# A change to a kernel

A Trainium2 kernel in Tile for eight cores. Each change is traced through the code before it is run; then its result is given, and at the end why.

## The inputs

From the reference program:

~~~python
kernel_name = 'mk_audio_tower_d1_tok_audfeat768_r4_4eade9'
~~~

The reference program's inputs, by name, type and shape, before any split over the cores:

~~~text
x: bfloat16 [128, 125, 192]
L0_tok_gamma: bfloat16 [192]
L0_tok_beta: bfloat16 [192]
L0_tok_w: bfloat16 [192]
L0_tok_b: bfloat16 [1]
L0_attn_w_qkv: bfloat16 [192, 2304]
L0_attn_w_out: bfloat16 [768, 192]
L0_attn_b_out: bfloat16 [192]
L0_ffn_shared_gate: bfloat16 [192, 384]
L0_ffn_shared_up: bfloat16 [192, 384]
L0_ffn_shared_down: bfloat16 [384, 192]
L0_ffn_routed_gate: bfloat16 [3, 192, 384]
L0_ffn_routed_up: bfloat16 [3, 192, 384]
L0_ffn_routed_down: bfloat16 [3, 384, 192]
L0_ffn_router_w: bfloat16 [192, 3]
L0_ffn_routing_bias: bfloat16 [3]
~~~

## The kernel

This version passes the check below. Lines that stand in the diff are not repeated here, as marked.

~~~python
import numpy as np
import ml_dtypes
from contextlib import ExitStack
import concourse.bass as bass
import concourse.tile as tile
from concourse import mybir
BF = mybir.dt.bfloat16
F32 = mybir.dt.float32
ACT = mybir.ActivationFunctionType
ALU = mybir.AluOpType
AX = mybir.AxisListType
ET = mybir.EngineType
NB, NT, KP, D = 16, 125, 87, 192
H, DH, E, I = 12, 64, 3, 384
HP = H // 2
INNER = H * DH
GB = 4
NG = NB // GB
GT = GB * KP
# ... lines 20 to 30 stand in the diff
    nc = tc.nc
    out = outs[0]
    x = ins["x"]
    ident_np = np.eye(128, dtype=np.float32).astype(ml_dtypes.bfloat16)
    iota_np = np.broadcast_to(np.arange(KP, dtype=np.float32), (128, KP)).astype(ml_dtypes.bfloat16)
    cb_np = np.concatenate([ident_np, iota_np], axis=1)
    tri_np = np.where(np.arange(NT)[None, :] < np.arange(128)[:, None], -1e-30, 0.0).astype(np.float32)
    cb_d = nc.inline_tensor(np.ascontiguousarray(cb_np), name="cbf")
    tri_d = nc.inline_tensor(tri_np, name="ctri")
# ... lines 40 to 53 stand in the diff
        x_sb = cp.tile([128, NB, D], BF, name="x_sb")
        gb = cp.tile([128, 3, D], BF, name="gb")
        b0 = cp.tile([128, 1], BF, name="b0")
        xv = x[:, :, :].rearrange("b n d -> n b d")
        def load_x(g):
            dma(out=x_sb[:NT, g * GB:(g + 1) * GB, :], in_=xv[:, g * GB:(g + 1) * GB, :])
        load_x(0)
        dma(out=gb[:, 0, :], in_=ins["L0_tok_gamma"][:].partition_broadcast(128))
        dma(out=gb[:, 1, :], in_=ins["L0_tok_w"][:].partition_broadcast(128))
        dma(out=cb[:, :], in_=cb_d[:, :])
        dma(out=tri[:, :], in_=tri_d[:, :])
        dma(out=gb[:, 2, :], in_=ins["L0_tok_beta"][:].partition_broadcast(128))
        dma(out=b0[:, :], in_=ins["L0_tok_b"][:].partition_broadcast(128))
        wqkv = cp.tile([128, 2, 3 * INNER], BF, name="wqkv")
        dma(out=wqkv[:, 0, :], in_=ins["L0_attn_w_qkv"][0:128, :])
        dma(out=wqkv[64:128, 1, :], in_=ins["L0_attn_w_qkv"][128:192, :])
        load_x(1)
        load_x(2)
        load_x(3)
# ... lines 73 to 80 stand in the diff
        dma(out=rw[0:64, 1, :], in_=rwd[128:192, :])
        dma(out=rw[64:128, 1, :], in_=rwd[0:64, :])
        dma(out=rw[:, 2, :], in_=rwd[64:192, :])
        rb = cp.tile([128, E], BF, name="rb")
        dma(out=rb[:, :], in_=ins["L0_ffn_routing_bias"][:].partition_broadcast(128))
        wgu = cp.tile([128, 2, 2, 4, I], BF, name="wgu")
        for j, nm in enumerate(("gate", "up")):
            s = ins["L0_ffn_shared_" + nm]
            r = ins["L0_ffn_routed_" + nm]
            dma(out=wgu[:, 0, j, 0, :], in_=s[0:128, :])
            dma(out=wgu[0:64, 1, j, 0, :], in_=s[128:192, :])
            dma(out=wgu[:, 0, j, 1:4, :], in_=r[:, 0:128, :].rearrange("e k i -> k e i"))
            dma(out=wgu[0:64, 1, j, 1:4, :], in_=r[:, 128:192, :].rearrange("e k i -> k e i"))
        wd = cp.tile([128, 4, 3, D], BF, name="wd")
# ... lines 95 to 112 stand in the diff
        bsum = cp.tile([128, 1], F32, name="bsum")
        csum = cp.tile([128, 1], F32, name="csum")
        STT(out=gw[:], in0=gb[:, 0, :], scalar=1.0, in1=gb[:, 1, :], op0=ALU.mult, op1=ALU.mult, accum_out=gsum[:])
        xn = cp.tile([128, NB, D], BF, name="xn")
# ... lines 117 to 144 stand in the diff
            if g == 0:
# ... lines 146 to 169 stand in the diff
            s3 = G[g]["s3"]
# ... lines 171 to 322 stand in the diff
            nc.vector.reciprocal(out=r[:n, 0], in_=r[:n, 1])
            nc.vector.tensor_reduce(out=m[:n, 0], in_=r[:n, 0], axis=AX.X, op=ALU.min)
            TT(out=r[:n, 1], in0=r[:n, 0], in1=m[:n, 0].to_broadcast([n, NCH, E]), op=ALU.not_equal)
            TT(out=m[:n, 1], in0=r[:n, 1, :, 1:2], in1=r[:n, 1, :, 2:3], op=ALU.mult)
            kp = r[:n, 2]
            TS(out=kp[:, :, 0:1], in0=m[:n, 1], scalar1=-1.0, scalar2=1.0, op0=ALU.mult, op1=ALU.add)
            STT(out=kp[:, :, 1:2], in0=m[:n, 1], scalar=1.0, in1=r[:n, 1, :, 2:3], op0=ALU.add, op1=ALU.subtract)
            nc.vector.tensor_copy(out=kp[:, :, 2:3], in_=r[:n, 1, :, 2:3])
            TT(out=r[:n, 1], in0=kp, in1=r[:n, 0], op=ALU.mult)
            nc.vector.tensor_reduce(out=m[:n, 0], in_=r[:n, 1], axis=AX.X, op=ALU.add)
            nc.vector.reciprocal(out=m[:n, 1], in_=m[:n, 0])
            G[g]["cw"] = cw = wk.tile([128, NCH, E], F32, name="cw")
            TT(out=cw[:n], in0=r[:n, 1], in1=m[:n, 1].to_broadcast([n, NCH, E]), op=ALU.mult)
        def gu_units(g):
# ... lines 337 to 377 stand in the diff
            for i, f in enumerate(a):
                f()
                while j < nb and (j + 1) * na <= (i + 1) * nb:
                    b[j]()
# ... lines 382 to 387 stand in the diff
        sel_a(1)
        q0 = qkv_units(0)
        for f in q0[:8]:
            f()
        sel_b(1)
# ... lines 393 to 421 stand in the diff
~~~

## The check

Each version is built for the chip and then run in the instruction-level simulator with its race detector on. The run must end, and the outputs must be finite and agree with the reference within bounds. A version can fail by a data race, a semaphore race, a deadlock, NaN or inf, wrong values, a read of memory that it has not written, or a refusal by the build. The simulator fills memory that was never written with NaN and refuses most reads of bytes that still belong to an earlier tile. Tile gives a tile its slot at its first write; tiles of one tag take their slots in the order in which the code first writes them, while other ready work may be reordered; a deadlock over slots is found when the kernel is built.

## Change 1, to the kernel above

~~~diff
--- before.py
+++ after.py
@@ -20,11 +20,8 @@
 CH = 116
 NCH = GT // CH
 EPS = 1e-5
-NBLK = HP * GB
-UB = 5
-NU = (NBLK + UB - 1) // UB
-TAB_A = "natural_log_exp_and_others"
-TAB_B = "silu_and_others"
+BIG = 1e26
+TAB = "exp_and_others"
 def input_shard_spec():
     return {"x": (("core_a", "core_b", "hbm"), None, None)}
 def kernel(tc, ins, outs):
@@ -40,14 +37,14 @@
     with ExitStack() as es:
         cp = es.enter_context(tc.sbuf_pool(name="const", bufs=1))
         wk = es.enter_context(tc.sbuf_pool(name="work", bufs=2))
-        pp = es.enter_context(tc.psum_pool(name="ps", bufs=4))
+        pp = es.enter_context(tc.psum_pool(name="ps", bufs=8))
         es.enter_context(tc.manual_schedule(engines={ET.PE, ET.Activation}))
         TT = nc.vector.tensor_tensor
         STT = nc.vector.scalar_tensor_tensor
         TS = nc.vector.tensor_scalar
         MM = nc.tensor.matmul
         def ps(dtype=F32):
-            return pp.tile([128, 2, 512 if dtype == F32 else 1024], dtype, name="ps2", tag="ps2")
+            return pp.tile([128, 512 if dtype == F32 else 1024], dtype, name="bank", tag="bank")
         dma = nc.sync.dma_start
         cb = cp.tile([128, 128 + KP], BF, name="cb")
         tri = cp.tile([128, NT], F32, name="tri")
@@ -73,8 +70,8 @@
         ident = cb[:, 0:128]
         iota = cb[:, 128:128 + KP]
         dma(out=x_sb[NT:NT + 1, :, :], in_=ins["L0_attn_b_out"][:].partition_broadcast(NB).unsqueeze(0))
-        wout = cp.tile([128, HP, D], BF, name="wout")
-        dma(out=wout[:, :, :], in_=ins["L0_attn_w_out"][:, :].rearrange("(a p) d -> p a d", p=128))
+        wo = cp.tile([128, HP, D], BF, name="wo")
+        dma(out=wo[:, :, :], in_=ins["L0_attn_w_out"][:, :].rearrange("(a p) d -> p a d", p=128))
         rw = cp.tile([128, 3, E], BF, name="rw")
         rwd = ins["L0_ffn_router_w"]
         dma(out=rw[:, 0, :], in_=rwd[0:128, :])
@@ -95,18 +92,26 @@
         dma(out=wd[:, 0, :, :], in_=ins["L0_ffn_shared_down"][:, :].rearrange("(a p) d -> p a d", p=128))
         dma(out=wd[:, 1:4, :, :].rearrange("p e a d -> p (e a) d"),
             in_=ins["L0_ffn_routed_down"][:, :, :].rearrange("e (a p) d -> p (e a) d", p=128))
-        ones = cp.tile([128, 64], BF, name="ones")
-        epst = cp.tile([128, 1], F32, name="epst")
+        ones = cp.tile([128, 1], BF, name="ones")
         P = cp.tile([128, NB, 2 * CH + KP], BF, name="P")
+        V1 = [cp.tile([128, GB, H, DH + 1], BF, name=f"V{i}") for i in range(2)]
+        zz = cp.tile([128, NB, 2, H], F32, name="zz")
+        fl = cp.tile([128, 1], F32, name="fl")
+        mhalf = cp.tile([128, GB], F32, name="mhalf")
+        nc.gpsimd.memset(mhalf[:, :], -0.5)
         nc.gpsimd.memset(P[96:128, 0:GB, CH:CH + KP], 1.0)
         nc.gpsimd.memset(wqkv[0:64, 1, :].bitcast(F32), 0.0)
+        nc.gpsimd.memset(V1[0][:, :, :, DH:], 1.0)
+        nc.gpsimd.memset(V1[1][:, :, :, DH:], 1.0)
         nc.gpsimd.memset(ones[:, :], 1.0)
-        nc.gpsimd.memset(epst[:, :], EPS)
+        nc.gpsimd.memset(fl[:, :], 0.0)
         nc.gpsimd.memset(P[96:128, GB:, CH:CH + KP], 1.0)
         nc.gpsimd.memset(P[:, :, 0:CH], 0.0)
         nc.gpsimd.memset(P[:, :, CH + KP:], 0.0)
         nc.gpsimd.memset(wgu[64:128, 1, :, :, :].bitcast(F32), 0.0)
-        nc.scalar.preload_act_table_set(TAB_A)
+        nc.gpsimd.tensor_scalar(out=wd[:].rearrange("p e a d -> p (e a d)"), in0=wd[:].rearrange("p e a d -> p (e a d)"),
+                                scalar1=0.5, scalar2=None, op0=ALU.mult)
+        nc.scalar.preload_act_table_set(TAB)
         gw = cp.tile([128, D], F32, name="gw")
         junk = cp.tile([128, D], F32, name="junk")
         gsum = cp.tile([128, 1], F32, name="gsum")
@@ -117,28 +122,23 @@
         rank = cp.tile([128, NB], F32, name="rank")
         sc = cp.tile([128, NB], F32, name="sc")
         rstd = cp.tile([128, NB], F32, name="rstd")
-        nmr = cp.tile([128, NB], F32, name="nmr")
+        mv = cp.tile([128, NB, 2], F32, name="mv")
         G = [dict() for _ in range(NG)]
-        def moments(t, st, n):
-            me, mo, ce, co = st[:n, :, 1], st[:n, :, 4], st[:n, :, 2], st[:n, :, 5]
-            TT(out=t[:n, 0], in0=me, in1=mo, op=ALU.add)
-            TT(out=t[:n, 1], in0=me, in1=mo, op=ALU.subtract)
-            TT(out=t[:n, 2], in0=ce, in1=co, op=ALU.add)
-            TT(out=t[:n, 1], in0=t[:n, 1], in1=t[:n, 1], op=ALU.mult)
-            STT(out=t[:n, 3], in0=t[:n, 1], scalar=D / 4.0, in1=t[:n, 2], op0=ALU.mult, op1=ALU.add)
+        def rsqrt(o, var, tmp):
+            nc.gpsimd.tensor_scalar(out=tmp, in0=var, scalar1=EPS, scalar2=None, op0=ALU.add)
+            nc.gpsimd.tensor_tensor(out=o, in0=tmp, in1=mhalf[:o.shape[0], 0:o.shape[1]], op=ALU.pow)
         def sel_a(g):
             bs = range(g * GB, (g + 1) * GB)
             gs = slice(g * GB, (g + 1) * GB)
             n = NT
             dot = wk.tile([128, GB], F32, name="dot")
             st = wk.tile([128, GB, 6], F32, name="st")
+            t = wk.tile([128, 6, GB], F32, name="tsm")
             for i, b in enumerate(bs):
                 nc.vector.bn_stats(out=st[:n, i, :], in_=x_sb[:n, b, :])
-            t = wk.tile([128, 10, GB], F32, name="tsm")
-            moments(t, st, n)
-            TS(out=t[:n, 4], in0=t[:n, 3], scalar1=1.0 / D, scalar2=EPS, op0=ALU.mult, op1=ALU.add)
-            nc.scalar.activation(out=t[:n, 5], in_=t[:n, 4], func=ACT.Ln)
-            nc.scalar.activation(out=t[:n, 6], in_=t[:n, 5], func=ACT.Exp, scale=-0.5)
+                nc.vector.bn_aggr(out=mv[:n, b, :], in_=st[:n, i, :])
+            mean, var = mv[:n, gs, 0], mv[:n, gs, 1]
+            rsqrt(t[:n, 0], var, t[:n, 5])
             for i, b in enumerate(bs):
                 STT(out=junk[:n], in0=x_sb[:n, b, :], scalar=1.0, in1=gw[:n], op0=ALU.mult, op1=ALU.mult,
                     accum_out=dot[:n, i:i + 1])
@@ -146,24 +146,23 @@
                 STT(out=junk[:], in0=gb[:, 2, :], scalar=1.0, in1=gb[:, 1, :], op0=ALU.mult, op1=ALU.mult,
                     accum_out=bsum[:])
                 TT(out=csum[:], in0=bsum[:], in1=b0[:], op=ALU.add)
-            TT(out=t[:n, 7], in0=t[:n, 6], in1=t[:n, 6], op=ALU.mult)
-            TT(out=t[:n, 7], in0=t[:n, 7], in1=t[:n, 4], op=ALU.mult)
-            TS(out=t[:n, 7], in0=t[:n, 7], scalar1=-0.5, scalar2=1.5, op0=ALU.mult, op1=ALU.add)
-            TT(out=rstd[:n, gs], in0=t[:n, 6], in1=t[:n, 7], op=ALU.mult)
-            STT(out=nmr[:n, gs], in0=t[:n, 0], scalar=-0.5, in1=rstd[:n, gs], op0=ALU.mult, op1=ALU.mult)
-            TT(out=t[:n, 8], in0=dot[:n, :], in1=rstd[:n, gs], op=ALU.mult)
-            STT(out=t[:n, 9], in0=nmr[:n, gs], scalar=gsum[:n, 0:1], in1=t[:n, 8], op0=ALU.mult, op1=ALU.add)
-            TS(out=sc[:n, gs], in0=t[:n, 9], scalar1=csum[:n, 0:1], scalar2=None, op0=ALU.add)
+                TS(out=gsum[:], in0=gsum[:], scalar1=-1.0, scalar2=None, op0=ALU.mult)
+            STT(out=t[:n, 3], in0=mean, scalar=gsum[:n, 0:1], in1=dot[:n, :], op0=ALU.mult, op1=ALU.add)
+            TT(out=t[:n, 1], in0=t[:n, 0], in1=t[:n, 0], op=ALU.mult)
+            STT(out=t[:n, 2], in0=var, scalar=EPS, in1=t[:n, 1], op0=ALU.add, op1=ALU.mult)
+            TS(out=t[:n, 2], in0=t[:n, 2], scalar1=-0.5, scalar2=1.5, op0=ALU.mult, op1=ALU.add)
+            TT(out=rstd[:n, gs], in0=t[:n, 0], in1=t[:n, 2], op=ALU.mult)
+            TT(out=t[:n, 4], in0=t[:n, 3], in1=rstd[:n, gs], op=ALU.mult)
+            TS(out=sc[:n, gs], in0=t[:n, 4], scalar1=csum[:n, 0:1], scalar2=None, op0=ALU.add)
             s3 = wk.tile([128, 3, GB], BF, name="s3")
             nc.vector.tensor_copy(out=s3[:n, 0], in_=sc[:n, gs])
-            TT(out=t[:n, 0], in0=sc[:n, gs], in1=s3[:n, 0], op=ALU.subtract)
-            nc.vector.tensor_copy(out=s3[:n, 1], in_=t[:n, 0])
-            TT(out=s3[:n, 2], in0=t[:n, 0], in1=s3[:n, 1], op=ALU.subtract)
+            TT(out=t[:n, 5], in0=sc[:n, gs], in1=s3[:n, 0], op=ALU.subtract)
+            nc.vector.tensor_copy(out=s3[:n, 1], in_=t[:n, 5])
+            TT(out=s3[:n, 2], in0=t[:n, 5], in1=s3[:n, 1], op=ALU.subtract)
             G[g]["s3"] = s3
-            if g > 0:
-                for i, b in enumerate(bs):
-                    nc.gpsimd.tensor_scalar(out=xn[:n, b, :], in0=x_sb[:n, b, :], scalar1=rstd[:n, b:b + 1],
-                                            scalar2=nmr[:n, b:b + 1], op0=ALU.mult, op1=ALU.add)
+            for i, b in enumerate(bs):
+                nc.gpsimd.tensor_scalar(out=xn[:n, b, :], in0=x_sb[:n, b, :], scalar1=mv[:n, b, 0:1],
+                                        scalar2=rstd[:n, b:b + 1], op0=ALU.subtract, op1=ALU.mult)
         def sel_b(g):
             bs = range(g * GB, (g + 1) * GB)
             n = NT
@@ -171,152 +170,159 @@
             srow = ps()
             for i, b in enumerate(bs):
                 for k in range(3):
-                    MM(srow[:n, 0, i * n:(i + 1) * n], lhsT=s3[:n, k, i:i + 1].to_broadcast([n, n]),
+                    MM(srow[:n, i * n:(i + 1) * n], lhsT=s3[:n, k, i:i + 1].to_broadcast([n, n]),
                        rhs=ident[:n, :n], start=(k == 0), stop=(k == 2))
-            if g == 0:
-                for i, b in enumerate(bs):
-                    nc.scalar.activation(out=xn[:n, b, :], in_=x_sb[:n, b, :], func=ACT.Identity,
-                                         scale=rstd[:n, b:b + 1], bias=nmr[:n, b:b + 1])
             jk = wk.tile([128, NT], BF, name="jk")
             for i, b in enumerate(bs):
-                STT(out=jk[:n], in0=srow[:n, 0, i * n:(i + 1) * n], scalar=sc[:n, b:b + 1], in1=tri[:n],
+                STT(out=jk[:n], in0=srow[:n, i * n:(i + 1) * n], scalar=sc[:n, b:b + 1], in1=tri[:n],
                     op0=ALU.subtract, op1=ALU.is_gt, accum_out=rank[:n, b:b + 1])
                 TS(out=P[:n, b, CH:CH + KP], in0=iota[:n], scalar1=rank[:n, b:b + 1], scalar2=None, op0=ALU.is_equal)
         def sel_c(g):
             n = NT
-            gx = ps()
-            for i in range(GB):
-                b = g * GB + i
-                sl = slice(i * KP, (i + 1) * KP)
-                MM(gx[:, 0, sl], lhsT=xn[:n, b, 0:128], rhs=P[:n, b, CH:CH + KP], start=True, stop=True)
-                MM(gx[:, 1, sl], lhsT=xn[:n, b, 64:192], rhs=P[:n, b, CH:CH + KP], start=True, stop=True)
             G[g]["xnT"] = xnT = wk.tile([128, 2, GT], BF, name="xnT")
-            nc.scalar.copy(out=xnT[:], in_=gx[:, :, 0:GT])
+            for k in range(2):
+                gx = ps()
+                for i in range(GB):
+                    b = g * GB + i
+                    MM(gx[:, i * KP:(i + 1) * KP], lhsT=xn[:n, b, k * 64:k * 64 + 128], rhs=P[:n, b, CH:CH + KP],
+                       start=True, stop=True)
+                if k == 0:
+                    nc.scalar.copy(out=xnT[:, k, :], in_=gx[:, 0:GT])
+                else:
+                    nc.vector.tensor_copy(out=xnT[:, k, :], in_=gx[:, 0:GT])
         def alloc_qkv(g):
             G[g]["qT"] = wk.tile([128, HP, GT], BF, name="qT")
             G[g]["kT"] = wk.tile([128, HP, GT], BF, name="kT")
-            G[g]["V"] = wk.tile([128, GB, INNER], BF, name="V")
             G[g]["oT"] = wk.tile([128, HP, GT], BF, name="oT")
         def qk_unit(g, p):
             xnT = G[g]["xnT"]
-            t = ps()
             for j in range(2):
+                t = ps()
                 e0 = j * INNER + p * 128
                 for k in range(2):
-                    MM(t[:, j, 0:GT], lhsT=wqkv[:, k, e0:e0 + 128], rhs=xnT[:, k, :], start=(k == 0), stop=(k == 1))
-            nc.scalar.copy(out=G[g]["qT"][:, p, :], in_=t[:, 0, 0:GT])
-            nc.vector.tensor_copy(out=G[g]["kT"][:, p, :], in_=t[:, 1, 0:GT])
+                    MM(t[:, 0:GT], lhsT=wqkv[:, k, e0:e0 + 128], rhs=xnT[:, k, :], start=(k == 0), stop=(k == 1))
+                if j == 0:
+                    nc.scalar.copy(out=G[g]["qT"][:, p, :], in_=t[:, 0:GT])
+                else:
+                    nc.vector.tensor_copy(out=G[g]["kT"][:, p, :], in_=t[:, 0:GT])
         def v_unit(g, b):
             xnT = G[g]["xnT"]
             bs = slice(b * KP, (b + 1) * KP)
-            t = ps()
             for j in range(2):
+                t = ps()
                 e0 = 2 * INNER + j * 384
                 for k in range(2):
-                    MM(t[:KP, j, 0:384], lhsT=xnT[:, k, bs], rhs=wqkv[:, k, e0:e0 + 384], start=(k == 0), stop=(k == 1))
-            nc.scalar.copy(out=G[g]["V"][:KP, b, :].rearrange("p (a e) -> p a e", a=2), in_=t[:KP, :, 0:384])
+                    MM(t[:KP, 0:384], lhsT=xnT[:, k, bs], rhs=wqkv[:, k, e0:e0 + 384], start=(k == 0), stop=(k == 1))
+                nc.scalar.copy(out=V1[g % 2][:KP, b, j * 6:(j + 1) * 6, 0:DH],
+                               in_=t[:KP, 0:384].rearrange("p (h d) -> p h d", h=6))
         def qkv_units(g):
             alloc_qkv(g)
             return [lambda p=p: qk_unit(g, p) for p in range(HP)] + [lambda b=b: v_unit(g, b) for b in range(GB)]
-        def at_r(g, u):
+        def at_r(g, u, mx=False):
             qT, kT = G[g]["qT"], G[g]["kT"]
-            blks = range(u * UB, min((u + 1) * UB, NBLK))
-            nb = len(blks)
-            T = ps()
-            for i, blk in enumerate(blks):
-                p, b = divmod(blk, GB)
-                bs = slice(b * KP, (b + 1) * KP)
+            b, hf = divmod(u, 2)
+            bs = slice(b * KP, (b + 1) * KP)
+            w = 3 * KP
+            def scores(T, a, bb, start):
+                for j in range(3):
+                    for par in range(2):
+                        r = slice(par * 64, par * 64 + 64)
+                        MM(T[par][:KP, j * KP:(j + 1) * KP], lhsT=a[r, hf * 3 + j, bs], rhs=bb[r, hf * 3 + j, bs],
+                           start=start, stop=True, skip_group_check=not start)
+            if mx:
+                S = [ps(), ps()]
+                scores(S, qT, kT, True)
+                nm = wk.tile([128, 2, 3], BF, name="nm", bufs=1)
                 for par in range(2):
-                    r = slice(par * 64, par * 64 + 64)
-                    MM(T[:KP, par, i * KP:(i + 1) * KP], lhsT=kT[r, p, bs], rhs=qT[r, p, bs], start=True, stop=True)
-            at = wk.tile([128, 2, UB * KP], BF, name="at", bufs=3)
-            nc.scalar.activation(out=at[:KP, :, 0:nb * KP], in_=T[:KP, :, 0:nb * KP], func=ACT.Exp, scale=DH ** -0.5)
+                    nc.vector.tensor_reduce(out=nm[:KP, par], in_=S[par][:KP, 0:w].rearrange("p (j m) -> p j m", j=3),
+                                            axis=AX.X, op=ALU.max, negate=True)
+            T = [ps(), ps()]
+            if mx:
+                for par in range(2):
+                    for j in range(3):
+                        MM(T[par][:KP, j * KP:(j + 1) * KP], lhsT=nm[:KP, par, j:j + 1].to_broadcast([KP, KP]),
+                           rhs=ident[:KP, :KP], start=(j == 0), stop=False, skip_group_check=True)
+            scores(T, kT, qT, not mx)
+            at = wk.tile([128, 2, w], BF, name="at", bufs=4)
+            for par in range(2):
+                nc.scalar.activation(out=at[:KP, par, :], in_=T[par][:KP, 0:w], func=ACT.Exp, scale=DH ** -0.5)
             G[g]["at", u] = at
         def at_c(g, u):
-            V, oT, at = G[g]["V"], G[g]["oT"], G[g]["at", u]
-            blks = range(u * UB, min((u + 1) * UB, NBLK))
-            w = len(blks) * KP
+            at = G[g]["at", u]
+            b, hf = divmod(u, 2)
             O = ps()
-            for i, blk in enumerate(blks):
-                p, b = divmod(blk, GB)
+            for j in range(3):
                 for par in range(2):
-                    h = 2 * p + par
-                    MM(O[par * 64:par * 64 + 64, 0, i * KP:(i + 1) * KP], lhsT=V[:KP, b, h * 64:(h + 1) * 64],
-                       rhs=at[:KP, par, i * KP:(i + 1) * KP], start=True, stop=True)
-            for par in range(2):
-                MM(O[par * 64:par * 64 + 64, 1, 0:w], lhsT=ones[:KP, :], rhs=at[:KP, par, 0:w], start=True, stop=True)
-            lz = wk.tile([128, UB * KP], F32, name="lz")
-            rz = wk.tile([128, UB * KP], F32, name="rz")
-            nc.scalar.activation(out=lz[:, 0:w], in_=O[:, 1, 0:w], func=ACT.Ln)
-            nc.scalar.activation(out=rz[:, 0:w], in_=lz[:, 0:w], func=ACT.Exp, scale=-1.0)
-            o0 = u * UB * KP
-            TT(out=oT[:].rearrange("p a n -> p (a n)")[:, o0:o0 + w], in0=O[:, 0, 0:w], in1=rz[:, 0:w], op=ALU.mult)
-        def attn_units(g):
-            units = [lambda: (at_r(g, 0), at_r(g, 1))]
-            for u in range(NU):
-                def f(u=u):
-                    at_c(g, u)
-                    if u + 2 < NU:
-                        at_r(g, u + 2)
-                units.append(f)
-            return units
-        def wout_units(g):
+                    i = 2 * j + par
+                    MM(O[:KP, i * (DH + 1):(i + 1) * (DH + 1)], lhsT=at[:KP, par, j * KP:(j + 1) * KP],
+                       rhs=V1[g % 2][:KP, b, hf * 6 + i, :], start=True, stop=True)
+            if hf == 0:
+                G[g]["o", b] = wk.tile([128, H, DH], BF, name="o", bufs=3)
+            Ov = O[:KP, 0:6 * (DH + 1)].rearrange("p (h d) -> p h d", h=6)
+            hs = slice(hf * 6, hf * 6 + 6)
+            z = zz[:KP, g * GB + b, :, hs]
+            nc.vector.tensor_copy(out=z[:, 0], in_=Ov[:, :, DH])
+            nc.vector.reciprocal(out=z[:, 1], in_=z[:, 0])
+            TT(out=G[g]["o", b][:KP, hs, :], in0=Ov[:, :, 0:DH], in1=z[:, 1].unsqueeze(2).to_broadcast([KP, 6, DH]), op=ALU.mult)
+        def at_x(g, b):
+            o = G[g]["o", b]
+            tp = ps(BF)
+            for p in range(HP):
+                nc.tensor.transpose(tp[:, p * 88:p * 88 + KP], in_=o[:KP, 2 * p:2 * p + 2, :].rearrange("p h d -> p (h d)"),
+                                    identity=ident[:KP, :KP])
+            nc.scalar.copy(out=G[g]["oT"][:, :, b * KP:(b + 1) * KP], in_=tp[:, 0:HP * 88].rearrange("p (a n) -> p a n", a=HP)[:, :, 0:KP])
+        def alloc_ffn(g):
+            G[g]["h"] = wk.tile([128, NCH, D], F32, name="h")
+            G[g]["hn"] = wk.tile([128, NCH, 2 * D], BF, name="hn", bufs=1)
+            G[g]["hnT"] = wk.tile([128, 3, GT], BF, name="hnT")
+            G[g]["lp"] = None
+        def wout(g, c):
+            n = CH
             hp = ps()
-            h = wk.tile([128, NCH, D], F32, name="h")
-            st = wk.tile([128, NCH, 6], F32, name="st2")
-            G[g]["h"], G[g]["st2"] = h, st
-            n = CH
-            def unit(c):
-                hs = hp[:n, c // 2, (c % 2) * D:(c % 2 + 1) * D]
-                t0 = g * GT + c * CH
-                bl = list(range(t0 // KP, (t0 + CH - 1) // KP + 1))
-                for i, b in enumerate(bl):
-                    o = CH + t0 - b * KP
-                    MM(hs, lhsT=P[:NT + 1, b, o:o + CH], rhs=x_sb[:NT + 1, b, :], start=(i == 0), stop=False)
-                for p in range(HP):
-                    MM(hs, lhsT=G[g]["oT"][:, p, c * CH:(c + 1) * CH], rhs=wout[:, p, :], start=False, stop=(p == HP - 1))
-                nc.scalar.copy(out=h[:n, c, :], in_=hs)
-                nc.vector.bn_stats(out=st[:n, c, :], in_=hs)
-            return [lambda c=c: unit(c) for c in range(NCH)]
-        def ln2(g):
+            hs = hp[:n, 0:D]
+            t0 = g * GT + c * CH
+            bl = list(range(t0 // KP, (t0 + CH - 1) // KP + 1))
+            for i, b in enumerate(bl):
+                o = CH + t0 - b * KP
+                MM(hs, lhsT=P[:NT + 1, b, o:o + CH], rhs=x_sb[:NT + 1, b, :], start=(i == 0), stop=False)
+            for p in range(HP):
+                MM(hs, lhsT=G[g]["oT"][:, p, c * CH:(c + 1) * CH], rhs=wo[:, p, :], start=False, stop=(p == HP - 1))
+            st = wk.tile([128, 6], F32, name="st2")
+            nc.vector.bn_stats(out=st[:n, :], in_=hs)
+            nc.scalar.copy(out=G[g]["h"][:n, c, :], in_=hs)
+            G[g]["st2"] = st
+        def ln_a(g, c):
             n = CH
             h, st = G[g]["h"], G[g]["st2"]
-            t = wk.tile([128, 8, NCH], F32, name="tsm2")
-            moments(t, st, n)
-            nc.scalar.activation(out=t[:n, 4], in_=t[:n, 3], func=ACT.Ln, scale=1.0 / D, bias=epst[:n, 0:1])
-            nc.scalar.activation(out=t[:n, 5], in_=t[:n, 4], func=ACT.Exp, scale=-0.5)
-            STT(out=t[:n, 6], in0=t[:n, 0], scalar=-0.5, in1=t[:n, 5], op0=ALU.mult, op1=ALU.mult)
-            hf = wk.tile([128, NCH, D], F32, name="hf", bufs=1)
-            hn = wk.tile([128, NCH, 2 * D], BF, name="hn", bufs=1)
-            G[g]["hn"] = hn
-            for c in range(NCH):
-                TS(out=hf[:n, c, :], in0=h[:n, c, :], scalar1=t[:n, 5, c:c + 1], scalar2=t[:n, 6, c:c + 1],
-                   op0=ALU.mult, op1=ALU.add)
-            nc.scalar.copy(out=hn[:n, :, 0:D], in_=hf[:n])
-            TT(out=hn[:n, :, D:], in0=hf[:n], in1=hn[:n, :, 0:D], op=ALU.subtract)
-        def tr(g):
-            n = CH
-            hn = G[g]["hn"]
+            m2 = wk.tile([128, 4], F32, name="m2")
+            nc.vector.bn_aggr(out=m2[:n, 0:2], in_=st[:n, :])
+            rsqrt(m2[:n, 2:3], m2[:n, 1:2], m2[:n, 3:4])
+            hf = wk.tile([128, D], F32, name="hf")
+            TS(out=hf[:n, :], in0=h[:n, c, :], scalar1=m2[:n, 0:1], scalar2=m2[:n, 2:3], op0=ALU.subtract, op1=ALU.mult)
+            G[g]["hf"] = hf
+        def ln_b(g, c):
+            n = CH
+            hn, hf = G[g]["hn"], G[g]["hf"]
+            nc.scalar.copy(out=hn[:n, c, 0:D], in_=hf[:n])
+            nc.gpsimd.tensor_tensor(out=hn[:n, c, D:], in0=hf[:n], in1=hn[:n, c, 0:D], op=ALU.subtract)
+        def tr(g, c):
+            n = CH
+            hn, hnT = G[g]["hn"], G[g]["hnT"]
             tp = ps(BF)
             for k in range(3):
-                for c in range(NCH):
-                    o = (k % 2) * GT + c * CH
-                    nc.tensor.transpose(tp[:, k // 2, o:o + CH], in_=hn[:n, c, k * 128:(k + 1) * 128],
-                                        identity=ident[:n, :n])
-            G[g]["hnT"] = hnT = wk.tile([128, 3, GT], BF, name="hnT")
-            nc.vector.tensor_copy(out=hnT[:, 0:2, :], in_=tp[:, 0, 0:2 * GT].rearrange("p (a t) -> p a t", a=2))
-            nc.vector.tensor_copy(out=hnT[:, 2, :], in_=tp[:, 1, 0:GT])
+                nc.tensor.transpose(tp[:, k * CH:(k + 1) * CH], in_=hn[:n, c, k * 128:(k + 1) * 128], identity=ident[:n, :n])
+            nc.vector.tensor_copy(out=hnT[:, :, c * CH:(c + 1) * CH], in_=tp[:, 0:3 * CH].rearrange("p (k n) -> p k n", k=3))
         def router(g):
             n = CH
             hnT = G[g]["hnT"]
             lp = ps()
             for c in range(NCH):
                 for k in range(3):
-                    MM(lp[:n, 0, c * E:(c + 1) * E], lhsT=hnT[:, k, c * CH:(c + 1) * CH], rhs=rw[:, k, :],
+                    MM(lp[:n, c * E:(c + 1) * E], lhsT=hnT[:, k, c * CH:(c + 1) * CH], rhs=rw[:, k, :],
                        start=(k == 0), stop=(k == 2))
             r = wk.tile([128, 4, NCH, E], F32, name="r")
             m = wk.tile([128, 2, NCH, 1], F32, name="m")
-            TT(out=r[:n, 0], in0=lp[:n, 0, 0:NCH * E].rearrange("p (c e) -> p c e", c=NCH),
+            TT(out=r[:n, 0], in0=lp[:n, 0:NCH * E].rearrange("p (c e) -> p c e", c=NCH),
                in1=rb[:n].unsqueeze(1).to_broadcast([n, NCH, E]), op=ALU.add)
             nc.scalar.activation(out=r[:n, 1], in_=r[:n, 0], func=ACT.Exp, scale=-1.0)
             TS(out=r[:n, 1], in0=r[:n, 1], scalar1=1.0, scalar2=None, op0=ALU.add)
@@ -337,41 +343,75 @@
             G[g]["hT"] = hT = wk.tile([128, 4, 3, GT], BF, name="hT")
             hnT = G[g]["hnT"]
             def unit(e, it):
-                gu = ps()
+                q = []
                 for j in range(2):
+                    q.append(ps())
                     for k in range(2):
-                        MM(gu[:, j, 0:GT], lhsT=wgu[:, k, j, e, it * 128:(it + 1) * 128], rhs=hnT[:, k, :],
+                        MM(q[j][:, 0:GT], lhsT=wgu[:, k, j, e, it * 128:(it + 1) * 128], rhs=hnT[:, k, :],
                            start=(k == 0), stop=(k == 1))
+                th = wk.tile([128, GT], F32, name="th")
                 sg = wk.tile([128, GT], BF, name="sg")
-                nc.scalar.activation(out=sg[:], in_=gu[:, 0, 0:GT], func=ACT.Silu)
-                TT(out=hT[:, e, it, :], in0=gu[:, 1, 0:GT], in1=sg[:], op=ALU.mult)
+                nc.scalar.activation(out=th[:], in_=q[0][:, 0:GT], func=ACT.Tanh, scale=0.5)
+                STT(out=sg[:], in0=th[:], scalar=1.0, in1=q[0][:, 0:GT], op0=ALU.add, op1=ALU.mult)
+                if (e * 3 + it) % 2:
+                    us = wk.tile([128, GT], BF, name="us")
+                    nc.scalar.copy(out=us[:], in_=q[1][:, 0:GT])
+                    nc.gpsimd.tensor_tensor(out=hT[:, e, it, :], in0=us[:], in1=sg[:], op=ALU.mult)
+                else:
+                    TT(out=hT[:, e, it, :], in0=q[1][:, 0:GT], in1=sg[:], op=ALU.mult)
             return [lambda e=e, it=it: unit(e, it) for e in range(4) for it in range(3)]
-        def dn_units(g):
+        def dn_units(g, last=False):
             hT, h, cw = G[g]["hT"], G[g]["h"], G[g]["cw"]
             n = CH
-            y = wk.tile([128, NCH, D], BF, name="y")
+            y = wk.tile([128, NCH * D + 2], BF, name="y")
+            yv = y[:, 0:NCH * D].rearrange("p (c d) -> p c d", c=NCH)
             def unit(c):
-                dn = ps()
+                dn = [ps(), ps()]
                 for e in range(4):
                     for it in range(3):
-                        MM(dn[:n, e // 2, (e % 2) * D:(e % 2 + 1) * D], lhsT=hT[:, e, it, c * CH:(c + 1) * CH],
+                        MM(dn[e // 2][:n, (e % 2) * D:(e % 2 + 1) * D], lhsT=hT[:, e, it, c * CH:(c + 1) * CH],
                            rhs=wd[:, e, it, :], start=(it == 0), stop=(it == 2))
                 a = wk.tile([128, D], F32, name="a")
-                TT(out=a[:n], in0=dn[:n, 0, 0:D], in1=h[:n, c, :], op=ALU.add)
+                TT(out=a[:n], in0=dn[0][:n, 0:D], in1=h[:n, c, :], op=ALU.add)
                 for e in range(1, 4):
-                    STT(out=(y[:n, c, :] if e == 3 else a[:n]), in0=dn[:n, e // 2, (e % 2) * D:(e % 2 + 1) * D],
+                    STT(out=(yv[:n, c, :] if e == 3 else a[:n]), in0=dn[e // 2][:n, (e % 2) * D:(e % 2 + 1) * D],
                         scalar=cw[:n, c, e - 1:e], in1=a[:n], op0=ALU.mult, op1=ALU.add)
-            return [lambda c=c: unit(c) for c in range(NCH)] + [lambda: send(g, y)]
-        def send(g, y):
-            ev = cp.tile([128, 8, NCH * D], BF, name=f"ev{g}")
-            with tc.collective(replica_groups=[list(range(8))], shared_outs=[ev[:CH]], sems=1) as cc:
+            us = [lambda c=c: unit(c) for c in range(NCH)]
+            if last:
+                return [lambda: flag(y)] + us + [lambda: send(g, y, NCH * D + 2)]
+            return us + [lambda: send(g, y)]
+        def flag(y):
+            am = wk.tile([128, 1], F32, name="am", bufs=1)
+            nc.vector.tensor_reduce(out=am[:KP], in_=zz[:KP].rearrange("p b a h -> p (b a h)"), axis=AX.X, op=ALU.max)
+            TS(out=fl[:KP], in0=am[:KP], scalar1=BIG, scalar2=0.0, op0=ALU.is_lt, op1=ALU.is_equal)
+            nc.vector.tensor_copy(out=y[:CH, NCH * D:], in_=fl[:CH].to_broadcast([CH, 2]))
+        def send(g, y, w=NCH * D):
+            ev = G[g]["ev"]
+            with tc.collective(replica_groups=[list(range(8))], shared_outs=[ev[:CH, :, 0:w]], sems=1) as cc:
                 (recv,) = cc.sems
-                inc = cc.remote_dma_broadcast_einops(ev[:CH], y[:CH].rearrange("p c d -> p (c d)"), remote_sem=recv,
+                inc = cc.remote_dma_broadcast_einops(ev[:CH, :, 0:w], y[:CH, 0:w], remote_sem=recv,
                                                      repeat="R p f -> S p R f")
-                cc.wait_inc(recv, inc, acquire=[ev[:CH]])
+                cc.wait_inc(recv, inc, acquire=[ev[:CH, :, 0:w]])
             ov = out[:, :, :].rearrange("b k d -> (b k) d").rearrange("(r g c p) d -> g r p c d", r=8, g=NG, c=NCH)
             for r in range(8):
-                dma(out=ov[g, r], in_=ev[:CH, r, :].rearrange("p (c d) -> p c d", c=NCH))
+                dma(out=ov[g, r], in_=ev[:CH, r, 0:NCH * D].rearrange("p (c d) -> p c d", c=NCH))
+        def tail_steps(g, mx=False):
+            alloc_ffn(g)
+            R = lambda u: at_r(g, u, mx)
+            C = lambda u: at_c(g, u)
+            X = lambda b: at_x(g, b)
+            W = lambda c: wout(g, c)
+            A = lambda c: ln_a(g, c)
+            B = lambda c: ln_b(g, c)
+            Tr = lambda c: tr(g, c)
+            seq = [
+                (R, 0, R, 1), (C, 0, R, 2), (C, 1, R, 3), (X, 0, C, 2, R, 4), (C, 3, R, 5), (X, 1, C, 4, R, 6),
+                (W, 0, C, 5, R, 7), (X, 2, C, 6, A, 0), (W, 1, C, 7, B, 0), (Tr, 0, A, 1), (X, 3, B, 1),
+                (W, 2, Tr, 1), (A, 2), (B, 2), (), (Tr, 2), (lambda _: router(g), 0)]
+            def run(st):
+                for i in range(0, len(st), 2):
+                    st[i](st[i + 1])
+            return [lambda st=st: run(st) for st in seq]
         def merge(a, b):
             na, nb = len(a), len(b)
             j = 0
@@ -382,6 +422,8 @@
                     j += 1
             for f in b[j:]:
                 f()
+        for g in range(NG):
+            G[g]["ev"] = cp.tile([128, 8, NCH * D + 2], BF, name=f"ev{g}")
         sel_a(0)
         sel_b(0)
         sel_c(0)
@@ -393,29 +435,37 @@
         for f in q0[8:]:
             f()
         sel_c(1)
-        nxt = qkv_units(1)
-        fill = nxt[:5]
-        nxt = nxt[5:]
         for g in range(NG):
-            merge(attn_units(g), fill)
-            for f in wout_units(g):
-                f()
-            ln2(g)
+            fill = []
+            if g > 0:
+                fill += gu_units(g - 1) + dn_units(g - 1)
             if g + 2 < NG:
-                sel_a(g + 2)
-            k = 6 if len(nxt) > 6 else len(nxt)
-            for f in nxt[:k]:
-                f()
-            tr(g)
-            if g + 2 < NG:
-                sel_b(g + 2)
-            router(g)
-            nc.scalar.preload_act_table_set(TAB_B)
-            merge(gu_units(g), nxt[k:])
-            if g + 2 < NG:
-                sel_c(g + 2)
-            nc.scalar.preload_act_table_set(TAB_A)
-            nxt = qkv_units(g + 2) if g + 2 < NG else []
-            fill = dn_units(g)
+                fill = [lambda: sel_a(g + 2)] + fill
+            if g + 1 < NG:
+                qk = qkv_units(g + 1)
+                fill += qk[:4]
+                if g + 2 < NG:
+                    fill += [lambda: sel_b(g + 2)]
+                fill += qk[4:]
+                if g + 2 < NG:
+                    fill += [lambda: sel_c(g + 2)]
+            merge(tail_steps(g), fill)
+        for f in gu_units(NG - 1):
+            f()
+        fill = dn_units(NG - 1, True)
         for f in fill:
             f()
+        bp = ps()
+        MM(bp[:1, 0:8], lhsT=ones[:CH, 0:1], rhs=G[NG - 1]["ev"][:CH, :, NCH * D:NCH * D + 1].rearrange("p r o -> p (r o)"),
+           start=True, stop=True)
+        bad = cp.tile([1, 1], mybir.dt.int32, name="bad")
+        nbf = cp.tile([1, 1], F32, name="nbf")
+        nc.vector.tensor_reduce(out=nbf[:], in_=bp[:1, 0:8], axis=AX.X, op=ALU.add)
+        nc.vector.tensor_copy(out=bad[:], in_=nbf[:])
+        nbad = nc.values_load(bad[:1, :1], min_val=0, max_val=8 * 128)
+        with tc.If(nbad > 0):
+            for g in range(NG):
+                sel_c(g)
+                for stage in (qkv_units, lambda g: tail_steps(g, True), gu_units, dn_units):
+                    for f in stage(g):
+                        f()
~~~

### Trace

1. Hunks in order.
 - Constants: `NBLK`, `UB`, `NU` go; `BIG` and one table set come.
 - Pools: PSUM becomes 8 slots of one bank, tag `bank`.
 - Setup: `wo`, `V1`, `zz`, `fl`, `mhalf`, memsets, and `wd` halved in place.
 - `sel_a`/`sel_b`: `bn_aggr` into `mv`, Pool `pow`, negated `gsum`, `xn` always on Pool.
 - `sel_c`, `qk_unit`, `v_unit`: one bank per half.
 - Attention: `at_r`, `at_c`, `at_x`, with the denominator as column 64 of V.
 - `wout`, `ln_a`, `ln_b`, `tr`, `router`: one 116-row chunk at a time.
 - FFN: Tanh for Silu, half the products on Pool.
 - End: `ev` 578 wide, a flag, and a retry under `tc.If`.

2. PSUM space. 512 fp32 or 1024 bf16 is 2 KiB, one bank; 8 slots make 8 banks. Widths: `srow` 4·125 = 500, `gx` 348, V 384, scores 261, O 6·65 = 390, `dn` 384. All fit.

3. Can the slots block PE, whose order is manual? Tile k+8 needs a free slot, so it needs the readers of some earlier tile. Each unit emits its readers before it ends: `qk_unit` takes 2 tiles, `unit` in FFN 2, `dn` 2, `at_r` 2, or 4 with `mx`. `merge` interleaves whole units, so no reader is traced after eight later tiles. ACT follows the same order. No cycle appears.

4. Same-bank groups. In `at_c`, each of six matmuls has `start=True, stop=True` on its own 65 columns; a later clear of bits touches no open group. In `scores`, par 0 (rows 0:64) writes `T[0]` and par 1 `T[1]`, so row tiles of the plain path use different banks, which is what the Trainium skill's PSUM page requires.

5. Head indices. `hf * 3 + j` is p; h = 2p+par = 6·hf + 2j + par, and `hf * 6 + i` with `i = 2 * j + par` agrees. Last: hf=1, j=2, par=1 gives head 11. O is [query, 65], its column 64 is the sum since `V1[...][:, :, :, DH:]` is memset to 1 and `v_unit` writes only `0:DH`.

6. Does the odd 87-wide transpose damage a neighbour? The skill's PSUM page says an odd count zeroes the following half-word. `p * 88` starts are even, column 87 of each group is padding, and `[:, :, 0:KP]` skips it. The last group ends at 528 of 1024. Closed. `tr` uses 116, even.

7. Tail order, first chunk. W0 needs oT columns 0..115, batches 0 and 1. X0 follows C0 and C1; X1 follows C2 and C3; W0 is in the next step. W1 needs 116..231, batches 1 and 2; X2 follows C4 and C5, one step earlier. W2 needs 232..347, batches 2 and 3; X3 comes after C6 and C7. `st2`: W0, A0, W1, A1, W2, A2, so each name is read before replacement. `hf`: A0, B0, A1, B1, A2, B2. Tr0, Tr1, Tr2 each follow their B. `router` comes last.

8. Slot turnover. `at` has 4 slots and R runs two ahead of C. `o` has 3, at most two live. `hn` has one, released by Tr2 of g before B0 of g+1. `h`, `hT`, `cw` of g−1 are read by the fill beside tail g, with 2 slots each. `V1[(g+1) % 2]` is refilled beside tail g, which reads the other parity; its old readers were in tail g−1, and Tile orders the overlap. `xnT(g+2)` is written after `qk[4:]` of g+1, replacing xnT(g).

9. Late binding: `lambda: sel_a(g + 2)` reads the loop's g, and `merge` calls it within the same trip. `dn_units(g - 1)` fetches `cw` when built, after `router(g-1)` ran. For g=3, `dn_units(NG - 1, True)` follows tail 3.

10. Selection arithmetic. Negated `gsum` gives t3 = dot − mean·gsum, then times rstd plus csum. The negation stands in `if g == 0` and `sel_a(0)` is called once, before every other use. Newton: y·(1.5 − 0.5·(var+EPS)·y²). `xn = (x − mean)·rstd`, right operand order. `mhalf` is written by memset and sliced [125,4] or [116,1]. Whether Pool takes `ALU.pow` the Trainium skill does not say; the operands are all SBUF fp32.

11. FFN. (tanh(g/2)+1)·g is 2·silu; `wd` is fully loaded by its two DMAs before the 0.5. Each DVE product has one PSUM input (`q[0]` with `th`, `q[1]` with `sg`). On odd units ACT copies `q[1]` to `us`, so Pool touches no PSUM. Exp and Tanh share `exp_and_others` on the skill's ScalarE page, so no switch is lost with the second preload.

12. Flag. `zz` has every batch, both halves, written by C0..C7 of four groups before `flag`. Test: (am < 1e26) == 0. `fl` rows 87..115 keep the memset zero, so `fl[:CH]` is written memory. `y` columns 576 and 577 are set only for the last group, and only there is w = 578 sent; other sends use 576. `ev` acquires the same slice, covering column 576 read by `bp`. The total is at most 8·87 = 696, below 1024.

13. Is the branch uniform? Every core sums all eight received flags, so all take the same side. With ordinary scores the sums stay far under 1e26 and the body is skipped. It must still build: its names come from the same functions, `nm` [87, 2, 3] is a max into bf16, not a sum. The body's collectives reuse `ev`; `shared_outs` and `acquire` name it. How the builder treats a collective in a conditional is not shown.

14. SBUF. Growth is mainly `V1` 12,480 bytes per partition, while `lz`, `rz` and V go. Constants are near 106 KB (`ev` 36,992) and work near 77 KB, well under 208 KiB.

15. Forecast: no fault found. The riskiest additions are the conditional holding collectives, and Pool `pow`. The riskiest data access is the `ev` column read by `bp`, closed by `acquire=[ev[:CH, :, 0:w]]` with w = 578. A pass is expected, with remaining doubt on the builder's handling of that branch.

Verdict before the run: it passes the check (chance of passing: 70 in 100).

### Result

The version passed the check.

## Why change 1 passed

A near version deadlocked:

~~~text
concourse.bass_interp.DeadlockException: Deadlock detected!
Tile cw_2127 (needed by I-2128, InstTensorTensor from kernel.py::341) is waiting for a slot of tag 'cw' (without tag= or offset=, a tile's tag is its name) of pool 'work' (bufs=2); all of that tag's slots are held by cw_1515, cw_847.
Tile a_2625 (needed by I-2626, InstTensorTensor from kernel.py::375) is waiting for a slot of tag 'a' (without tag= or offset=, a tile's tag is its name) of pool 'work' (bufs=2); all of that tag's slots are held by a_2582, a_2601.
[cut]
~~~

From that version to this one:

~~~diff
--- before.py
+++ after.py
@@ -269,7 +269,7 @@
             tp = ps(BF)
             for p in range(HP):
-                nc.tensor.transpose(tp[:, p * KP:(p + 1) * KP], in_=o[:KP, 2 * p:2 * p + 2, :].rearrange("p h d -> p (h d)"),
+                nc.tensor.transpose(tp[:, p * 88:p * 88 + KP], in_=o[:KP, 2 * p:2 * p + 2, :].rearrange("p h d -> p (h d)"),
                                     identity=ident[:KP, :KP])
-            nc.scalar.copy(out=G[g]["oT"][:, :, b * KP:(b + 1) * KP], in_=tp[:, 0:HP * KP].rearrange("p (a n) -> p a n", a=HP))
+            nc.scalar.copy(out=G[g]["oT"][:, :, b * KP:(b + 1) * KP], in_=tp[:, 0:HP * 88].rearrange("p (a n) -> p a n", a=HP)[:, :, 0:KP])
         def alloc_ffn(g):
             G[g]["h"] = wk.tile([128, NCH, D], F32, name="h")
@@ -467,4 +467,5 @@
             for g in range(NG):
                 sel_c(g)
-                for f in qkv_units(g) + tail_steps(g, True) + gu_units(g) + dn_units(g):
-                    f()
+                for stage in (qkv_units, lambda g: tail_steps(g, True), gu_units, dn_units):
+                    for f in stage(g):
+                        f()
~~~

The version holds most narrowly in the retry under `tc.If`. `dn_units` reads `cw = G[g]["cw"]` when it is called, not when its units run. `router` rebinds `G[g]["cw"]` only when the last step of `tail_steps` runs. The passing line `for stage in (qkv_units, lambda g: tail_steps(g, True), gu_units, dn_units):` calls `dn_units` after that step, so its units read the retry's own `cw`.

The near version built `qkv_units(g) + tail_steps(g, True) + gu_units(g) + dn_units(g)` before running any of it. The closure then held the main pass's `cw`, while `h` and `hT` were already rebound by `alloc_ffn` and `gu_units`. That stretched each old tile's life into the retry. The tag has two slots. The message shows cw_847 and cw_1515 holding both while cw_2127 waits; likely these are the tiles of groups 0, 1 and 2. Group 2's `router` would then need a slot that only the retry frees, and the retry comes after the main pass. The stuck `a` tiles are likely the result, since `dn` units read `cw`.

The message shows the two slots held; the deciding rule is Tile's, that a slot is released only after every access to its tile. The other hunk only respaces `tp` in `at_x` and touches no `cw` tile. The near version gave no program. The pass does not show whether the retry ran.

The trace in hindsight. The forecast was right. Step 9 came nearest: it states that `dn_units(g - 1)` "fetches `cw` when built, after `router(g-1)` ran", which is true of the main loop, where `tail_steps(g-1)` has run first. It never put the same question to the retry, the place the near version broke; step 13 covers the retry with "its names come from the same functions", which is true but traces no tile's lifetime. Step 8 counts slots for the main pass alone. No step that the verdict rests on is false; step 1 is loose in listing `router` as one chunk at a time, since one call takes all three chunks. The pass settles step 13's open doubt about building collectives in a conditional, for the build, and step 10's about Pool `pow`, for the build and simulator; the chip was not run.

To carry over. When units are built as closures and run later, check which dictionary entries are read at construction: an entry rebound only by a unit that runs later yields the old tile, and keeps its slot held until that late reader.
